# A change to a kernel

A Trainium2 kernel in raw Bass. Each change is traced through the code before it is run; then its result is given, and at the end why.

## The inputs

The reference program's inputs, by name, type and shape:

~~~text
x: float32 [32, 64, 512]
ctx_4096: float32 [32, 64, 512]
L0_xattn_Wq: float32 [64, 64]
L0_xattn_bq: float32 [64]
L0_xattn_Wk: float32 [64, 64]
L0_xattn_bk: float32 [64]
L0_xattn_Wv: float32 [64, 64]
L0_xattn_bv: float32 [64]
L0_xattn_Wo: float32 [64, 64]
L0_xattn_bo: float32 [64]
L0_ffn_w_gate: float32 [1376, 512]
L0_ffn_w_up: float32 [1376, 512]
L0_ffn_w_down: float32 [512, 1376]
L0_ffn_s_gate: float32 [1]
L0_ffn_s_up: float32 [1]
L0_ffn_s_down: float32 [1]
L1_xattn_Wq: float32 [512, 64]
L1_xattn_Wk: float32 [512, 64]
L1_xattn_Wv: float32 [512, 64]
L1_xattn_Wo: float32 [64, 512]
L1_xattn_bo: float32 [64]
L1_xattn_g: float32 [1, 64, 1]
L1_ffn_W: float32 [512, 512]
L1_ffn_b: float32 [512]
L1_ffn_A: float32 [512, 32]
L1_ffn_Bmat: float32 [32, 512]
L1_ffn_LiMEs: float32 [8, 32]
~~~

## The kernel

This version passes the check below. Parts that the changes do not touch are left out, as marked.

~~~python
import math
from contextlib import ExitStack
import concourse.bass as bass
from concourse import mybir
from concourse.alu_op_type import AluOpType as ALU
F32, F16, BF16 = mybir.dt.float32, mybir.dt.float16, mybir.dt.bfloat16
ACT = mybir.ActivationFunctionType
X = mybir.AxisListType.X
P = 128
D = 64
L = 512
HEADS = L // D
NC = L // P
BATCHES = 32
TILES = BATCHES * D // P
HALF = (slice(0, D), slice(D, P))
# ... lines 17 to 24 left out
LN_SCALE = 24
CTX0 = 80 * (TILES // 2)
def chunk(ap, c, n=P):
    return ap[:, c * n:(c + 1) * n]
def exists(i, n):
    return not isinstance(i, int) or 0 <= i < n
def wait(eng, sem, value):
    if not isinstance(value, int) or value > 0:
        eng.wait_ge(sem, value)
# ... lines 34 to 53 left out
class Scope:
    def __init__(self, nc, ctx, tag):
        self.nc, self.ctx, self.tag = nc, ctx, tag
    def sb(self, name, shape, dt=F32):
        return self.ctx.enter_context(self.nc.sbuf_tensor(f"{self.tag}_{name}", shape, dt))
    def ps(self, name, shape, dt=F32):
        return self.ctx.enter_context(self.nc.psum_tensor(f"{self.tag}_{name}", shape, dt))
# ... lines 61 to 73 left out
def row_rstd(k, n, start):
    r = k.rs
    def on_vector(dve):
        start(dve)
        dve.tensor_scalar(r.v[:, :], k.mv[:, :, 1], EPS, None, ALU.add).then_inc(r.v_ok, 1)
        dve.wait_ge(r.y_ok, n + 1)
# ... lines 80 to 87 left out
    def on_scalar(act):
        act.wait_ge(r.v_ok, n + 1)
        act.activation(r.ln[:, :], r.v[:, :], ACT.Ln).then_inc(r.ln_ok, 1)
        act.wait_ge(r.ln_ok, n + 1)
        act.activation(r.y[:, :], r.ln[:, :], ACT.Exp, scale=-0.5).then_inc(r.y_ok, 1)
    return on_vector, on_scalar
def setup(nc, a, k):
    with ExitStack() as ctx:
# ... lines 96 to 101 left out
        psW = s.ps("psW", [P, 512])
# ... lines 103 to 123 left out
        def _(act):
            act.dma_start(brow[0:1, 0, :], a["bq0"].unsqueeze(0)).then_inc(k.b_in, 16)
            act.dma_start(brow[0:1, 1, :], a["bk0"].unsqueeze(0)).then_inc(k.b_in, 16)
            for n, w in enumerate((a["Wq0"], a["Wk0"], a["Wv0"], a["Wo0"])):
                for h in range(2):
                    act.dma_start(w_two[HALF[h], n, :], w).then_inc(w_in, 16)
            for h in range(2):
                act.dma_start(k.bv2[HALF[h], :], a["bv0"].unsqueeze(1)).then_inc(w_in, 16)
                act.dma_start(k.bo2[HALF[h], :], a["bo0"].unsqueeze(1)).then_inc(w_in, 16)
# ... lines 133 to 135 left out
            for h in range(2):
                act.activation(k.wT0[HALF[h], :, h * D:(h + 1) * D],
                               psW[0:D, :].rearrange("p (n m) -> p n m", n=4)[:, :, h * D:(h + 1) * D],
                               ACT.Copy).then_inc(wT_ok, 1)
# ... lines 140 to 154 left out
        def _(dve):
            consts = ((k.ones, 1.0), (k.ones32, 1.0), (k.bias_rows[0], 0.0), (k.bias_rows[1], 0.0),
                      (k.bias_rows[2], 0.0), (k.blk, 0.0), (k.m_round, ROUND), (k.m_minus, -ROUND),
                      (k.half_ln, 0.5 * LN_SCALE * math.log(2.0)))
# ... lines 159 to 161 left out
            for h in range(2):
                dve.memset(k.blk[HALF[h], h * D:(h + 1) * D], 1.0).then_inc(const_ok, 1)
            dve.wait_ge(ident_ok, 2)
            dve.tensor_copy(k.ident16[:, :], k.ident[:, :]).then_inc(const_ok, 1)
# ... lines 166 to 198 left out
        def _(pe):
            pe.wait_ge(ident_ok, 1)
            pe.wait_ge(w_in, 16 * 12)
            for n in range(4):
                mm = pe.transpose(chunk(psW, n)[0:D, :], w_two[:, n, :], k.ident[:, :])
            mm.then_inc(w_ps, 1)
def later_loads(nc, a, k):
    late = k.late
    loads = [(late.brow[0:1, :], a["b1"].unsqueeze(0))]
    for h in range(2):
        loads.append((k.bo1[HALF[h], :], a["bo1"].unsqueeze(1)))
        loads.append((k.g8[HALF[h], :], a["g1"].rearrange("a d b -> (a d) b")))
# ... lines 211 to 262 left out
def later_weights(s, k, ps):
# ... lines 264 to 268 left out
    def on_scalar(act):
        for n, w in enumerate((k.wq_hi, k.wk_hi)):
            act.wait_ge(tr, 2 + n)
            act.activation(w[:, :], ps[n][:, :], ACT.Copy).then_inc(out1, 1)
        act.activation(k.A_hi[:, :, :], late.A4[:, :, :], ACT.Copy, scale=W_SCALE).then_inc(out1, 1)
        for i in range(NC):
            act.wait_ge(tr, 5 + i)
            act.activation(k.WT_hi[:, i, :], ps[WT_BANK[i]][:, :], ACT.Copy, scale=W_SCALE).then_inc(out1, 1)
    def on_vector(dve):
        dve.wait_ge(tr, 1)
        dve.tensor_copy(late.wo1T[:, :, :], ps[6][:, 0:NC * D].rearrange("p (n m) -> p n m", n=NC)).then_inc(out0, 1)
        for n, (hi, lo) in enumerate(((k.wq_hi, k.wq_lo), (k.wk_hi, k.wk_lo))):
            dve.wait_ge(out1, n + 1)
            dve.tensor_tensor(lo[:, :], ps[n][:, :], hi[:, :], ALU.subtract).then_inc(out0, 1)
        dve.wait_ge(tr, 4)
        for r in range(2):
            for b, rows in enumerate(HALF):
                dve.tensor_scalar(k.wv_wo[rows, r:HEADS:2, b * D:(b + 1) * D],
                                  ps[2 + r][0:D, :].rearrange("p (h m) -> p h m", h=HEADS)[:, r:HEADS:2, :],
# ... lines 288 to 291 left out
        for i in range(NC):
            dve.wait_ge(out1, 4 + i)
            dve.scalar_tensor_tensor(out=k.WT_lo[:, i, :], in0=ps[WT_BANK[i]][:, :], scalar=W_SCALE,
                                     in1=k.WT_hi[:, i, :], op0=ALU.mult, op1=ALU.subtract).then_inc(out0, 1)
    def on_tensor(pe):
        for c in range(NC):
            mm = pe.transpose(ps[6][:, c * D:(c + 1) * D], chunk(late.wo1, c), k.ident[0:D, 0:D])
        mm.then_inc(tr, 1)
        for n in range(2):
            for c in range(NC):
                mm = pe.transpose(chunk(ps[n], c), late.wdup[:, n, c, :], k.ident[:, :])
            mm.then_inc(tr, 1)
        pe.wait_ge(out0, 1)
        for h in range(HEADS):
            r = HALF[h % 2]
            mm = pe.matmul(ps[2 + h % 2][0:D, h * D:(h + 1) * D], late.wv1[r, h // 2, :], late.wo1T[r, h // 2, :],
                           start=True, stop=True)
        mm.then_inc(tr, 1)
        for i in range(NC):
            if i == 3:
                pe.wait_ge(out0, 2)
            for o in range(NC):
                mm = pe.transpose(chunk(ps[WT_BANK[i]], o), late.w_nat[:, o, i * P:(i + 1) * P], k.ident[:, :])
            mm.then_inc(tr, 1)
    return on_vector, on_scalar, on_tensor, out0, out1
def load_context0(sp, a, k, i, p):
# ... lines 318 to 320 left out
    for r in range(2):
        for b in range(2):
            sp.dma_start(k.ctx_h[p][HALF[r], b], par[i, r, :, b]).then_inc(k.ctx_in[p], 16)
def attention0(nc, a, k):
    with ExitStack() as ctx:
# ... lines 326 to 345 left out
        psQ, psK, psV, psS, psW, psO = (s.ps("ps" + n, [P, 512]) for n in "QKVSWO")
        (zero_ok, xn_ok, q_ps, k_ps, v_ps, s_ps, w_ps, o_ps, q_ok, k_ok, v_ok, mx_ok, sh_ok, ex_ok, sm_ok, rs_ok, pn_ok,
         wp_ok, x_ok, st_ok, mv_ok, ab_ok) = (s.sem(n) for n in (
             "zero_ok xn_ok q_ps k_ps v_ps s_ps w_ps o_ps q_ok k_ok v_ok mx_ok sh_ok ex_ok sm_ok rs_ok pn_ok "
# ... lines 350 to 402 left out
        def _(dve):
# ... lines 404 to 406 left out
            def step(i, p, j):
# ... lines 408 to 415 left out
                if exists(u, TILES):
                    dve.wait_ge(o_ps, u + 1)
# ... lines 418 to 425 left out
                if exists(i, TILES):
# ... lines 427 to 429 left out
                    for r in range(2):
                        dve.tensor_copy(k_t[HALF[r], :, :, r, :],
                                        psK[HALF[r], :].rearrange("p (c b e) -> p b c e", b=2, e=D)).then_inc(k_ok, 1)
# ... lines 433 to 442 left out
        def _(act):
# ... lines 444 to 450 left out
            def step(i, p, j, weights=False):
                t, u = i - 1, i - 2
                if exists(t, TILES):
                    act.wait_ge(sh_ok, t + 1)
                    wait(act, pn_ok, t)
                    act.activation(ex[:, :], sh[:, :], ACT.Exp, scale=D ** -0.5).then_inc(ex_ok, 1)
                weight_sum(i, 0, weights)
                if exists(i, TILES):
                    act.wait_ge(q_ps, i + 1)
                    act.activation(q_t[:, :], psQ[:, :], ACT.Copy).then_inc(q_ok, 1)
                    act.wait_ge(v_ps, i + 1)
                    act.wait_ge(zero_ok, 3)
                    for r in range(2):
                        act.activation(v_h[p][HALF[r], :, :, r, :],
                                       psV[HALF[r], :].rearrange("p (b c e) -> p b c e", b=2, e=D), ACT.Identity,
                                       bias=k.bv2[HALF[r], :]).then_inc(v_ok, 1)
                weight_sum(i, 1, weights)
                if exists(t, TILES):
                    act.wait_ge(w_ps, t + 1)
                    act.activation(wp[:, :], psW[:, :], ACT.Copy).then_inc(wp_ok, 1)
                weight_sum(i, 2, weights)
                if exists(u, TILES):
                    act.wait_ge(mv_ok, u + 2)
                    hold(act, ab_ok, u, k.passed)
                    act.activation(dump[:, :], k.x[:, u, :], ACT.Abs, scale=-1.0, bias=k.mv[:, u, 0:1],
# ... lines 476 to 488 left out
        def _(pe):
            def step(i, p, j):
                t = i - 1
                if exists(i, TILES):
# ... lines 493 to 495 left out
                    for c in range(NC):
                        mm = pe.matmul(chunk(psQ, c), chunk(xn[p], c), k.wT0[:, 0, :], start=False, stop=True,
                                       skip_group_check=True)
# ... lines 499 to 502 left out
                    for c in range(NC):
                        mm = pe.matmul(chunk(psK, c), chunk(ctx_n[p], c), k.wT0[:, 1, :], start=False,
                                       stop=True, skip_group_check=True)
# ... lines 506 to 509 left out
                if exists(t, TILES):
                    pe.wait_ge(pn_ok, t + 1)
                    for c in range(NC):
                        mm = pe.matmul(chunk(psW, c), chunk(pn, c), k.wT0[:, 3, :], start=True, stop=True)
                    mm.then_inc(w_ps, 1)
                if exists(i, TILES):
# ... lines 516 to 518 left out
                    for c in range(NC):
                        for b in range(2):
                            mm = pe.matmul(psS[HALF[b], c * P:(c + 1) * P], q_t[:, c * P + b * D:c * P + b * D + D],
                                           k_t[:, b, c, :, :], start=True, stop=True)
                    mm.then_inc(s_ps, 1)
                if exists(t, TILES):
# ... lines 525 to 527 left out
                    for c in range(NC):
                        for b in range(2):
                            mm = pe.matmul(psO[HALF[b], c * P:(c + 1) * P], wp[:, c * P + b * D:c * P + b * D + D],
                                           v_h[1 - p][:, b, c, :, :], start=True, stop=True)
                    mm.then_inc(o_ps, 1)
            sweep(pe, step, TILES, 1)
def ternary_weights(nc, a, k):
    with ExitStack() as ctx:
# ... lines 536 to 542 left out
        ps = [s.ps(f"ps{i}", [P, 512]) for i in range(8)]
        psT, psM = ps[0:6], ps[7]
# ... lines 545 to 547 left out
        vec_w, act_w, pe_w, out0, out1 = later_weights(s, k, ps)
# ... lines 549 to 577 left out
        def _(act):
# ... lines 579 to 581 left out
            for m in ON_ACT:
                n, w = pieces[m]
                act.activation(w, w, ACT.Identity, scale=inv[:, n:n + 1], bias=k.m_round[:, :]).then_inc(q1_act, 1)
# ... lines 585 to 654 left out
def feed_forward(nc, a, k):
    with ExitStack() as ctx:
# ... lines 657 to 674 left out
        psG = [s.ps(f"psG{i}", [P, 512]) for i in range(3)]
        psU = [s.ps(f"psU{i}", [P, 512]) for i in range(3)]
        psD = [s.ps(f"psD{p}", [P, 512]) for p in range(2)]
        (y_ok, yr_ok, xq_ok, g_ps, u_ps, r1_ok, r2_ok, h_ok, gm_ok, gd_ok, gi_ok, qs_ok, os_ok, hr_ok, hq_ok, pad_ok, d_ps, x_ok,
         st_ok, mv_ok) = (s.sem(n) for n in (
             "y_ok yr_ok xq_ok g_ps u_ps r1_ok r2_ok h_ok gm_ok gd_ok gi_ok qs_ok os_ok hr_ok hq_ok pad_ok d_ps x_ok "
# ... lines 681 to 710 left out
        def _(dve):
            def quantise(i):
                wait(dve, yr_ok, i)
                dve.tensor_scalar(y, k.x[:, i, :], k.mv[:, i, 0:1], k.s4[:, i:i + 1], ALU.subtract,
                                  ALU.mult).then_inc(y_ok, 1)
                dve.wait_ge(y_ok, i + 1)
# ... lines 717 to 721 left out
            def result(u):
                dve.wait_ge(d_ps, u + 1)
                dve.scalar_tensor_tensor(out=k.x[:, u, :], in0=psD[u % 2][:, :], scalar=os_[u % 4][:, :], in1=k.x[:, u, :],
                                         op0=ALU.mult, op1=ALU.add).then_inc(x_ok, 1)
# ... lines 726 to 754 left out
            for i in range(TILES + 3):
                u = i - 3
                for n in range(NB):
# ... lines 758 to 761 left out
                    if n == 0 and 0 <= u:
                        result(u)
# ... lines 764 to 768 left out
        def _(act):
            def gate(i, n):
                w = FFB[n][1] - FFB[n][0]
                act.wait_ge(g_ps, NB * i + n + 1)
                act.activation(r1[n][:, 0:w], psG[n][:, 0:w], ACT.Relu, scale=k.sg[:, i:i + 1]).then_inc(r1_ok, 1)
# ... lines 774 to 815 left out
def key_side(nc, a, k):
    with ExitStack() as ctx:
# ... lines 818 to 828 left out
        psK = [s.ps(f"psK{i}", [P, 2, 512]) for i in range(2)]
        psT = [s.ps(f"psT{b}", [P, 512]) for b in range(2)]
        psG = s.ps("psG", [P, 512])
        psM = s.ps("psM", [P, 512])
# ... lines 833 to 850 left out
        def _(dve):
# ... lines 852 to 867 left out
            def matrix(t):
                dve.wait_ge(rl_ok, t + 1)
                dve.wait_ge(m_ps, t + 1)
                dve.tensor_tensor(k.M[:, 2 * t:2 * t + 2, :, :], psM[:, :].rearrange("p (c b d) -> p b c d", b=2, d=D),
# ... lines 872 to 891 left out
        def _(act):
            def transposed(t):
                act.wait_ge(c_ps, t + 1)
                wait(act, g_ps, NC * (t - 1))
                act.activation(cT[t % 2][:, :, :].rearrange("p a b -> p (a b)"), psM[:, :], ACT.Copy).then_inc(cT_ok, 1)
# ... lines 897 to 907 left out
            for t in range(TILES + 1):
                for c in range(NC):
                    if t < TILES and c < NC - 1:
                        act.wait_ge(t_ps, 2 * NC * t + 2 * c + 1)
                        wait(act, g_ps, NC * (t - 1) + c + 1)
                        act.activation(eT[0][:, c, :], psT[0][:, :], ACT.Copy).then_inc(eT_act, 1)
                    if t + 1 + (c + 1) // NC < TILES:
                        exponentials(t + 1 + (c + 1) // NC, (c + 1) % NC)
                    if c == 0 and t > 0:
                        act.wait_ge(g_ps, NC * t)
                        wait(act, m_ps, t - 1)
                        act.activation(gT[:, :], psG[:, :], ACT.Copy).then_inc(gT_ok, 1)
                    if c == 1 and t + 1 < TILES:
                        transposed(t + 1)
        @block.tensor
        def _(pe):
            def context(t):
                pe.wait_ge(lo_ok, t + 1)
                wait(pe, M_ok, t - 2)
                for c in range(NC):
                    mm = pe.transpose(chunk(psM, c), chunk(cf[t % 2], c), k.ident[:, :])
                mm.then_inc(c_ps, 1)
            def keys(t, c):
                pe.wait_ge(lo_ok, t + 1)
                wait(pe, ek_ok, 2 * NC * t + 2 * c - 2)
                products = ((k.wk_hi, cs_hi[t % 2]), (k.wk_hi, cs_lo[t % 2]), (k.wk_lo, cs_hi[t % 2]))
                for n, (w, x) in enumerate(products):
                    for b in range(2):
                        mm = pe.matmul(psK[c % 2][:, b, :], w[HALF[b], c * P:(c + 1) * P], x[HALF[b], :],
                                       start=n == 0, stop=n == 2)
                mm.then_inc(k_ps, 1)
            def turn(t, j, b):
                pe.wait_ge(ek_ok, 2 * NC * t + 2 * NC)
                if b == 0 and j > 0:
                    pe.wait_ge(eT_act, (NC - 1) * t + j)
                else:
                    wait(pe, eT_dve, 5 * t - 1 if b == 0 else 5 * t + j)
                for c in range(NC):
                    mm = pe.transpose(chunk(psT[b], c), chunk(ek[t % 2][b][:, c, :], j), k.ident[:, :])
                mm.then_inc(t_ps, 1)
            def gather(t, j):
                if j == 0:
                    pe.wait_ge(cT_ok, t + 1)
                    wait(pe, gT_ok, t)
                if j < NC - 1:
                    pe.wait_ge(eT_act, (NC - 1) * t + j + 1)
                pe.wait_ge(eT_dve, 5 * t + j + 1 + j // (NC - 1))
                for b in range(2):
                    mm = pe.matmul(psG[HALF[b], :], cT[t % 2][:, j, b * D:(b + 1) * D], eT[b][:, j, :], start=j == 0,
                                   stop=j == NC - 1)
                mm.then_inc(g_ps, 1)
            def matrix(t):
                pe.wait_ge(gT_ok, t + 1)
                pe.wait_ge(cT_ok, min(t + 3, TILES))
                wait(pe, M_ok, t)
                for n in range(HEADS):
                    mm = pe.matmul(chunk(psM, n // 2)[HALF[n % 2], :], gT[:, n * D:(n + 1) * D], k.wv_wo[:, n, :],
                                   start=True, stop=True)
                mm.then_inc(m_ps, 1)
            for c in range(NC + 1):
                keys(c // NC, c % NC)
                if c == 0:
                    context(0)
            for t in range(TILES + 1):
                for c in range(NC):
                    if t + 1 + (c + 1) // NC < TILES:
                        keys(t + 1 + (c + 1) // NC, (c + 1) % NC)
                    if t < TILES:
                        turn(t, c, 0)
                        turn(t, c, 1)
                    if c > 0 and t < TILES:
                        gather(t, c - 1)
                    if c == 0 and t > 0:
                        gather(t - 1, NC - 1)
                    if c == 1 and t + 1 < TILES:
                        context(t + 1)
                    if c == 2 and t > 0:
                        matrix(t - 1)
def query_side(nc, a, k):
    with ExitStack() as ctx:
        s = Scope(nc, ctx, "query")
        gbo = s.sb("gbo", [P, 1])
        nmean = s.sb("nmean", [P, TILES])
        xn = s.sb("xn", [P, L])
        xs_hi = [s.sb(f"xs_hi{p}", [P, L], F16) for p in range(2)]
        xs_lo = [s.sb(f"xs_lo{p}", [P, L], F16) for p in range(2)]
        mq = [s.sb(f"mq{p}", [P, 2, 32], BF16) for p in range(2)]
        mT = [s.sb(f"mT{p}", [D, P], BF16) for p in range(2)]
        eq = [s.sb(f"eq{i}", [P, 2 * HEADS, D]) for i in range(3)]
# ... lines 997 to 1003 stand in the diff
        inv = s.sb("inv", [P, L])
        z = s.sb("z", [P, L])
# ... lines 1006 to 1012 stand in the diff
             "init_ok xn_ok hi_ok lo_ok q_ps mq_ok r_ps mT_ok f_ps eq_ok lq_ok rq_ok qn_ok x_ps qT_ok o_ps "
             "y_ok sq_ok ss_ps ln_ok inv_ok z_ok x_ok st_ok mv_ok").split())
        vec_x, act_x = row_rstd(k, 2, lambda e: None)
        block = s.block()
        SLOTS = TILES * NC
        LAST = SLOTS + 8
        def is_slot(g):
            return 0 <= g < SLOTS
        def is_tile(t):
            return 0 <= t < TILES
        @block.vector
        def _(dve):
            def low(t):
                dve.wait_ge(hi_ok, t + 1)
                wait(dve, q_ps, NC * (t - 1))
                dve.tensor_tensor(xs_lo[t % 2][:, :], xn[:, :], xs_hi[t % 2][:, :], ALU.subtract).then_inc(lo_ok, 1)
            def queries_max(g):
                dve.wait_ge(q_ps, g + 1)
                wait(dve, r_ps, g - 1)
                dve.tensor_reduce(mq[g % 2][:, :, 0:HEADS], psQ[g % 2][:, :, :].rearrange("p b (h d) -> p b h d", d=D), X,
                                  ALU.max, negate=True).then_inc(mq_ok, 1)
            def sums(g):
                dve.wait_ge(eq_ok, g + 1)
                wait(dve, rq_ok, g)
                dve.tensor_reduce(lq[:, :], eq[g % 3][:, :, :], X, ALU.add).then_inc(lq_ok, 1)
                dve.wait_ge(lq_ok, g + 1)
                wait(dve, qn_ok, g - 1)
                dve.reciprocal(rq[g % 2][:, :], lq[:, :]).then_inc(rq_ok, 1)
            def normalised(u):
                dve.wait_ge(inv_ok, u + 1)
                wait(dve, x_ok, u)
                dve.scalar_tensor_tensor(out=z[:, :], in0=inv[:, :], scalar=1e12, in1=y[:, :], op0=ALU.min,
                                         op1=ALU.mult).then_inc(z_ok, 1)
            def stats(u):
                dve.wait_ge(x_ok, u + 1)
                wait(dve, mv_ok, u)
                dve.bn_stats(six[:, :], k.x[:, u, :]).then_inc(st_ok, 1)
                dve.wait_ge(st_ok, u + 1)
                dve.bn_aggr(k.mv[:, u, :], six[:, :]).then_inc(mv_ok, 1)
            for p in range(2):
                dve.memset(mq[p][:, :, :], 0.0).then_inc(init_ok, 1)
            dve.tensor_scalar(nmean[:, :], k.mv[:, :, 0], -1.0, None, ALU.mult).then_inc(init_ok, 1)
            dve.tensor_tensor(gbo[:, :], k.g8[:, :], k.bo1[:, :], ALU.mult).then_inc(init_ok, 1)
            dve.wait_ge(init_ok, 4)
            vec_x(dve)
            low(0)
            for g in range(LAST):
                t, c = g // NC, g % NC
                if is_slot(g):
                    queries_max(g)
                if c == 1 and is_tile(t - 3):
                    stats(t - 3)
                if c == 2 and is_tile(t + 1):
                    low(t + 1)
                if c == 3 and is_tile(t - 2):
                    normalised(t - 2)
                if is_slot(g - 1):
                    sums(g - 1)
            stats(TILES - 1)
        @block.gpsimd
        def _(pool):
            def normed(t):
                wait(pool, lo_ok, t)
                wait(pool, hi_ok, t)
                pool.tensor_scalar(xn[:, :], k.x[:, t, :], nmean[:, t:t + 1], k.rstd[:, t:t + 1], ALU.add,
                                   ALU.mult).then_inc(xn_ok, 1)
            def high(t):
                pool.wait_ge(xn_ok, t + 1)
                wait(pool, q_ps, NC * (t - 1))
                pool.tensor_scalar(xs_hi[t % 2][:, :], xn[:, :], 1.0, 0.0, ALU.mult, ALU.add).then_inc(hi_ok, 1)
            pool.wait_ge(k.rs.rstd_ok, 3)
            normed(0)
            high(0)
            for g in range(LAST):
                t, c = g // NC, g % NC
                if c == 0 and is_tile(t + 1):
                    normed(t + 1)
                if c == 1 and is_tile(t + 1):
                    high(t + 1)
                if c == 3 and is_tile(t - 2):
                    u = t - 2
                    pool.wait_ge(z_ok, u + 1)
                    pool.tensor_tensor(k.x[:, u, :], k.x[:, u, :], z[:, :], ALU.add).then_inc(x_ok, 1)
                if is_slot(g - 1):
                    m = g - 1
                    pool.wait_ge(rq_ok, m + 1)
                    wait(pool, x_ps, m - 1)
                    pool.tensor_tensor(qn[m % 2][:, :, :], eq[m % 3][:, :, :],
                                       rq[m % 2][:, :].unsqueeze(2).broadcast_to([P, 2 * HEADS, D]),
                                       ALU.mult).then_inc(qn_ok, 1)
        @block.scalar
        def _(act):
            def exponentials(g):
                act.wait_ge(f_ps, g + 1)
                wait(act, qn_ok, g - 2)
# ... lines 1108 to 1124 stand in the diff
                act.activation(sq[:, :], psF[:, :], ACT.Square, bias=k.bo1[:, :]).then_inc(sq_ok, 1)
# ... lines 1126 to 1132 stand in the diff
                act.activation(inv[:, :], ln[:, :], ACT.Exp, scale=-0.5, bias=k.half_ln[:, :]).then_inc(inv_ok, 1)
            act.wait_ge(init_ok, 4)
            act_x(act)
            for g in range(LAST):
# ... lines 1137 to 1153 stand in the diff
                t, c = g // NC, g % NC
                pe.wait_ge(lo_ok, t + 1)
                wait(pe, eq_ok, g - 1)
                products = ((xs_hi[t % 2], k.wq_hi), (xs_lo[t % 2], k.wq_hi), (xs_hi[t % 2], k.wq_lo))
                for n, (x, w) in enumerate(products):
                    for b in range(2):
                        mm = pe.matmul(psQ[g % 2][:, b, :], x[HALF[b], c * P:(c + 1) * P], w[HALF[b], :], start=n == 0,
                                       stop=n == 2, skip_group_check=True)
                mm.then_inc(q_ps, 1)
# ... lines 1163 to 1169 stand in the diff
                    rows = slice(32 * b, 32 * b + 32)
                    mm = pe.matmul(psQ[g % 2][:, b, :], mT[g % 2][rows, :], k.ind[rows, :], start=False, stop=True,
                                   skip_group_check=True)
                mm.then_inc(f_ps, 1)
            def turn(g):
                pe.wait_ge(qn_ok, g + 1)
                wait(pe, qT_ok, g)
                for b in range(2):
                    for j in range(NC):
                        mm = pe.transpose(psX[:, b, j * P:(j + 1) * P],
# ... lines 1180 to 1212 stand in the diff
    with ExitStack() as ctx:
        s = Scope(nc, ctx, "proj")
        x_s = [s.sb(f"x_s{p}", [P, L]) for p in range(2)]
        x_hi = [s.sb(f"x_hi{p}", [P, NC, P], F16) for p in range(2)]
        x_lo = [s.sb(f"x_lo{p}", [P, NC, P], F16) for p in range(2)]
        psT = [s.ps(f"psT{i}", [P, 512]) for i in range(2)]
        psH = [s.ps(f"psH{i}", [P, 512]) for i in range(2)]
        psZ = [s.ps(f"psZ{i}", [P, 512]) for i in range(2)]
        t_ps, xs_ok, xhi_ok, xlo_ok, z_ps, z_ok, h_ps, hs_ok, x_ok = (s.sem(n) for n in (
            "t_ps xs_ok xhi_ok xlo_ok z_ps z_ok h_ps hs_ok x_ok").split())
        vec_x, act_x = row_rstd(k, 3, lambda e: None)
        block = s.block()
        @block.scalar
        def _(act):
            def high(i, p):
                act.wait_ge(t_ps, i + 1)
                wait(act, h_ps, i - 1)
                act.activation(x_hi[p][:, :, :].rearrange("p a b -> p (a b)"), psT[p][:, :], ACT.Copy).then_inc(xhi_ok, 1)
            def step(i, p, j):
                if exists(i + 1, TILES):
                    high(i + 1, 1 - p)
                hold(act, z_ps, i + 1, k.passed)
                act.activation(k.zT[:, i, :], psZ[p][:, 0:P], ACT.Copy, scale=1.0 / W_SCALE).then_inc(z_ok, 1)
            act_x(act)
            high(0, 0)
            sweep(act, step, TILES, 0)
        @block.vector
        def _(dve):
            def normed(i, p):
                wait(dve, t_ps, i - 1)
                dve.tensor_scalar(x_s[p][:, :], k.x[:, i, :], k.mv[:, i, 0:1], k.rstd[:, bass.ds(i, 1)], ALU.subtract,
                                  ALU.mult).then_inc(xs_ok, 1)
            def low(i, p):
                dve.wait_ge(xhi_ok, i + 1)
                dve.tensor_tensor(x_lo[p][:, :, :].rearrange("p a b -> p (a b)"), psT[p][:, :],
                                  x_hi[p][:, :, :].rearrange("p a b -> p (a b)"), ALU.subtract).then_inc(xlo_ok, 1)
            def step(i, p, j):
                if exists(i + 1, TILES):
                    low(i + 1, 1 - p)
                if exists(i + 2, TILES):
                    normed(i + 2, p)
                dve.wait_ge(h_ps, i + 1)
                dve.tensor_scalar(k.Hs[:, i, :], psH[p][:, 0:EXPERTS], 1.0 / W_SCALE, None, ALU.mult).then_inc(hs_ok, 1)
                dve.scalar_tensor_tensor(out=k.x[:, i, :], in0=psH[p][:, :], scalar=1.0 / W_SCALE, in1=k.x[:, i, :],
                                         op0=ALU.mult, op1=ALU.add).then_inc(x_ok, 1)
            vec_x(dve)
            normed(0, 0)
            normed(1, 1)
            low(0, 0)
            sweep(dve, step, TILES, 0)
        @block.tensor
        def _(pe):
            def up(i, p):
                pe.wait_ge(xs_ok, i + 1)
                wait(pe, xlo_ok, i - 1)
                for c in range(NC):
                    mm = pe.transpose(chunk(psT[p], c), chunk(x_s[p], c), k.ident[:, :])
                mm.then_inc(t_ps, 1)
            def step(i, p, j):
                if exists(i + 1, TILES):
                    up(i + 1, 1 - p)
                pe.wait_ge(xlo_ok, i + 1)
                wait(pe, z_ok, i - 1)
                parts = ((k.A_hi, x_hi[p]), (k.A_lo, x_hi[p]), (k.A_hi, x_lo[p]))
                for m, (w, xT) in enumerate(parts):
                    for c in range(NC):
                        mm = pe.matmul(psZ[p][:, 0:P], w[:, c, :], xT[:, c, :], start=m == 0 and c == 0,
                                       stop=m == 2 and c == NC - 1)
                mm.then_inc(z_ps, 1)
                wait(pe, x_ok, i - 1)
                pe.matmul(psH[p][:, :], k.ones[:, :], k.bias_rows[2][:, :], start=True, stop=False)
                parts = ((x_hi[p], k.WT_hi), (x_hi[p], k.WT_lo), (x_lo[p], k.WT_hi))
                for m, (xT, w) in enumerate(parts):
                    for c in range(NC):
                        mm = pe.matmul(psH[p][:, :], xT[:, c, :], w[:, c, :], start=False,
                                       stop=m == 2 and c == NC - 1)
                mm.then_inc(h_ps, 1)
            up(0, 0)
            sweep(pe, step, TILES, 0)
def experts(nc, a, k):
    TE = [P, TILES, EXPERTS]
    with ExitStack() as ctx:
# ... lines 1295 to 1307 left out
        psA = s.ps("psA", [P, 512])
        psB = s.ps("psB", [P, 512])
        psP = s.ps("psP", [P, 4, 512])
        psD = [psA, psB, s.ps("psD2", [P, 512]), s.ps("psD3", [P, 512])]
# ... lines 1312 to 1392 left out
        def _(act):
# ... lines 1394 to 1396 left out
            act.activation(w[:, :, :], u[:, :, :], ACT.Exp, scale=-2.0).then_inc(act_ok, 1)
            for q in range(4):
                act.wait_ge(zp_ok, q + 1)
                act.activation(zs[:, :].rearrange("p (g q n) -> p q g n", q=4, n=P)[:, q],
                               zp[:, :].rearrange("p (g q n) -> p q g n", q=4, n=P)[:, q], ACT.Copy).then_inc(zs_ok, 1)
# ... lines 1402 to 1408 left out
        def _(pe):
# ... lines 1410 to 1418 left out
            for q in range(4):
                mm = pe.transpose(chunk(psB, q), wf[:, 4 * q:4 * q + 4, :].rearrange("p a b -> p (a b)"), k.ident[:, :])
# ... lines 1421 to 1429 left out
            for n, t in enumerate(order):
# ... lines 1431 to 1433 left out
                pe.matmul(psD[n % 4][:, :], chunk(zs, t), k.bm_parts[:, :], start=True, stop=True).then_inc(d_ps, 1)
def program(nc, a):
    with ExitStack() as ctx:
# ... lines 1437 to 1442 left out
        k.rs.v, k.rs.ln, k.rs.y, k.rs.t = (s.sb("rs_" + n, [P, TILES]) for n in ("v", "ln", "y", "t"))
        k.rs.v_ok, k.rs.ln_ok, k.rs.y_ok, k.rs.t_ok, k.rs.rstd_ok = (
            s.sem("rs_" + n) for n in ("v_ok", "ln_ok", "y_ok", "t_ok", "rstd_ok"))
# ... lines 1446 to 1448 left out
        k.ident16 = s.sb("ident16", [P, P], BF16)
# ... lines 1450 to 1453 left out
        k.blk = s.sb("blk", [P, P])
# ... lines 1455 to 1500 left out
        with ExitStack() as ctx_c:
            c = Scope(nc, ctx_c, "all")
            k.M = c.sb("M", [P, BATCHES, NC, D])
# ... lines 1504 to 1529 left out
~~~

## The check

Each version is built for the chip and then run in the instruction-level simulator with its race detector on. The run must end, and the outputs must be finite and agree with the reference within bounds. A version can fail by a data race, a semaphore race, a deadlock, NaN or inf, wrong values, a read of memory that it has not written, or a refusal by the build. The simulator fills memory that was never written with NaN and refuses most reads of bytes that still belong to an earlier tile.

## Change 1, to the kernel above

~~~diff
--- before.py
+++ after.py
@@ -997,7 +997,7 @@
         lq = s.sb("lq", [P, 2 * HEADS])
         rq = [s.sb(f"rq{p}", [P, 2 * HEADS]) for p in range(2)]
         qn = [s.sb(f"qn{p}", [P, 2 * HEADS, D]) for p in range(2)]
-        qT = [s.sb(f"qT{p}", [P, 2 * NC, L]) for p in range(2)]
+        qT = [s.sb(f"qT{p}", [P, 2 * NC, P]) for p in range(2)]
         y = s.sb("y", [P, L])
         sq = s.sb("sq", [P, L])
         ln = s.sb("ln", [P, L])
@@ -1006,7 +1006,8 @@
         six = s.sb("six", [P, 6])
         psQ = [s.ps(f"psQ{i}", [P, 2, 512]) for i in range(2)]
         psX = s.ps("psX", [P, 2, 512])
-        psR = s.ps("psR", [D, P], BF16)
+        psN = s.ps("psN", [P, 512])
+        psR = psN[0:D, 0:D].bitcast(BF16)
         psF = s.ps("psF", [P, 512])
         (init_ok, xn_ok, hi_ok, lo_ok, q_ps, mq_ok, r_ps, mT_ok, f_ps, eq_ok, lq_ok, rq_ok, qn_ok, x_ps, qT_ok, o_ps,
          y_ok, sq_ok, ss_ps, ln_ok, inv_ok, z_ok, x_ok, st_ok, mv_ok) = (s.sem(n) for n in (
@@ -1108,17 +1109,16 @@
                 act.activation(eq[g % 3][:, :, :].rearrange("p h d -> p (h d)"), psQ[g % 2][:, :, :].rearrange("p b n -> p (b n)"),
                                ACT.Exp).then_inc(eq_ok, 1)
             def transposed(g):
-                t, c = g // NC, g % NC
                 act.wait_ge(x_ps, g + 1)
-                wait(act, o_ps, t - 1)
-                act.activation(qT[t % 2][:, :, c * P:(c + 1) * P], psX[:, :, :].rearrange("p b (j n) -> p (b j) n", n=P),
+                wait(act, o_ps, g - 1)
+                act.activation(qT[g % 2][:, :, :].rearrange("p j n -> p (j n)"), psX[:, :, :].rearrange("p b n -> p (b n)"),
                                ACT.Copy).then_inc(qT_ok, 1)
             def shift(g):
                 act.wait_ge(r_ps, g + 1)
                 wait(act, f_ps, g - 1)
-                act.activation(mT[g % 2][:, :], psR[:, :], ACT.Copy).then_inc(mT_ok, 1)
+                act.activation(mT[g % 2][:, :], psR, ACT.Copy).then_inc(mT_ok, 1)
             def result(u):
-                act.wait_ge(o_ps, u + 1)
+                act.wait_ge(o_ps, NC * u + NC)
                 wait(act, z_ok, u)
                 act.activation(y[:, :], psF[:, :], ACT.Identity, scale=k.g8[:, :], bias=gbo[:, :]).then_inc(y_ok, 1)
                 wait(act, ss_ps, u)
@@ -1126,7 +1126,7 @@
             def norm_ln(u):
                 act.wait_ge(ss_ps, u + 1)
                 wait(act, inv_ok, u)
-                act.activation(ln[:, :], psF[:, :], ACT.Ln, scale=2.0 ** LN_SCALE).then_inc(ln_ok, 1)
+                act.activation(ln[:, :], psN[:, :], ACT.Ln, scale=2.0 ** LN_SCALE).then_inc(ln_ok, 1)
             def norm_inv(u):
                 act.wait_ge(ln_ok, u + 1)
                 wait(act, z_ok, u)
@@ -1137,17 +1137,16 @@
                 t, c = g // NC, g % NC
                 if is_slot(g - 1):
                     exponentials(g - 1)
+                if is_tile(t - 2) and c == 0:
+                    result(t - 2)
+                if is_tile(t - 2) and c == 1:
+                    norm_ln(t - 2)
                 if is_slot(g - 3):
                     transposed(g - 3)
                 if is_slot(g):
                     shift(g)
-                if is_tile(t - 2):
-                    if c == 0:
-                        result(t - 2)
-                    if c == 1:
-                        norm_ln(t - 2)
-                    if c == 2:
-                        norm_inv(t - 2)
+                if is_tile(t - 2) and c == 2:
+                    norm_inv(t - 2)
         @block.tensor
         def _(pe):
             def queries(g):
@@ -1163,7 +1162,8 @@
             def shift(g):
                 pe.wait_ge(mq_ok, g + 1)
                 wait(pe, mT_ok, g)
-                pe.transpose(psR[:, :], mq[g % 2][:, :, :].rearrange("p b n -> p (b n)"), k.ident16[:, :]).then_inc(r_ps, 1)
+                wait(pe, ln_ok, (g - 1) // NC - 1)
+                pe.transpose(psR, mq[g % 2][:, :, :].rearrange("p b n -> p (b n)"), k.ident16[:, :]).then_inc(r_ps, 1)
             def fold(g):
                 pe.wait_ge(mT_ok, g + 1)
                 for b in range(2):
@@ -1180,33 +1180,30 @@
                                           qn[g % 2][:, b * HEADS + 2 * j:b * HEADS + 2 * j + 2, :].rearrange("p h d -> p (h d)"),
                                           k.ident[:, :])
                 mm.then_inc(x_ps, 1)
-            def out(t, j):
-                if j == 0:
-                    pe.wait_ge(qT_ok, NC * t + NC)
-                    wait(pe, ln_ok, t)
-                for b in range(2):
-                    mm = pe.matmul(psF[HALF[b], :], k.M[:, 2 * t + b, j, :], qT[t % 2][:, b * NC + j, :], start=j == 0,
-                                   stop=j == NC - 1)
-                if j == NC - 1:
-                    mm.then_inc(o_ps, 1)
+            def out(g):
+                t, c = g // NC, g % NC
+                pe.wait_ge(qT_ok, g + 1)
+                wait(pe, y_ok, t)
+                wait(pe, sq_ok, t)
+                for j in range(NC):
+                    for b in range(2):
+                        mm = pe.matmul(chunk(psF, c)[HALF[b], :], k.M[:, 2 * t + b, j, :], qT[g % 2][:, b * NC + j, :],
+                                       start=j == 0, stop=j == NC - 1, skip_group_check=True)
+                mm.then_inc(o_ps, 1)
             for g in range(LAST):
                 t, c = g // NC, g % NC
                 if is_slot(g):
                     queries(g)
                 if is_slot(g - 1):
                     fold(g - 1)
+                if c == 1 and is_tile(t - 2):
+                    pe.wait_ge(sq_ok, t - 1)
+                    wait(pe, mT_ok, min(g, SLOTS))
+                    pe.matmul(psN[:, :], k.blk[:, :], sq[:, :], start=True, stop=True).then_inc(ss_ps, 1)
                 if is_slot(g - 3):
                     turn(g - 3)
-                if c == 3 and is_tile(t - 1):
-                    out(t - 1, 0)
-                    out(t - 1, 1)
-                if c == 0 and is_tile(t - 2):
-                    out(t - 2, 2)
-                    out(t - 2, 3)
-                if c == 1 and is_tile(t - 2):
-                    pe.wait_ge(sq_ok, t - 1)
-                    pe.wait_ge(y_ok, t - 1)
-                    pe.matmul(psF[:, :], k.blk[:, :], sq[:, :], start=True, stop=True).then_inc(ss_ps, 1)
+                if is_slot(g - 4):
+                    out(g - 4)
                 if is_slot(g):
                     shift(g)
 def projection(nc, a, k):
~~~

### Trace

1. The hunks in order.
 - `qT` shrinks from `[P, 8, 512]` to `[P, 8, 128]` per buffer.
 - `psR` stops being its own PSUM tensor and becomes `psN[0:D, 0:D].bitcast(BF16)`; `psN` is a new full bank.
 - ACT `transposed` writes `qT[g % 2]` and waits `o_ps` at g-1. `shift` reads the `psR` view. `result` waits `o_ps` at 4u+4.
 - `norm_ln` reads `psN` instead of `psF`.
 - On ACT, `result` and `norm_ln` move ahead of `transposed` and `shift`.
 - PE `shift` gains a wait on `ln_ok`.
 - PE `out` now runs once per slot, into one 128-column chunk of `psF`, with waits on `qT_ok`, `y_ok` and `sq_ok`. The sum-of-squares matmul moves to `psN`, gains a wait on `mT_ok` and loses its `y_ok` wait.

2. Space and shapes. `psQ` takes 2×2 banks, `psX` 2, `psN` 1 and `psF` 1, which makes 8, all of PSUM. `qT` drops by 12 KiB per buffer, so SBUF use shrinks. 64 fp32 columns read as bf16 give `[64, 128]`. The transpose input `mq[g % 2]` flattens to `[128, 64]`, so its output is `[64, 128]` in bf16, equal to the input dtype, and `mT` is `[D, P]`. The Trainium skill's PSUM page has 2-byte transposes write aligned pairs at unit step; the run of 128 is even and starts at byte 0 of the bank, so every element lands at its own address. No printed line shows another `.bitcast` on a slice, so that call is unconfirmed.

3. Does the new `qT` layout keep the values? `psX[:, :, :]` flattened is (b, j, n), and `qT[g % 2]` flattened is (j', n) with j' = b·4+j, 1024 elements on each side. `out` reads `qT[g % 2][:, b * NC + j, :]`, `[128, 128]`, with `k.M[:, 2 * t + b, j, :]`, `[128, 64]`, giving `[64, 128]` for `chunk(psF, c)[HALF[b], :]`. This is the same product as before, cut into columns c·128 onward.

4. Do the start flags in `psF` harm each other? Within a slot, b=0 and b=1 touch different quadrants, and each chunk runs j=0..3 to the end before the next slot starts. A `start` in chunk 1 clears the written bits of the bank in those quadrants, but chunk 0 has finished accumulating and its data stays. PE matmuls complete in program order. No open sum is lost.

5. `qT` and `psX` reuse. `transposed(g)` overwrites the buffer last read by `out(g-2)`; `wait(act, o_ps, g - 1)` means that outs 0..g-2 are done. `out(g)` has `pe.wait_ge(qT_ok, g + 1)`. `turn` keeps `wait(pe, qT_ok, g)` against the read of `psX`. Slot 2 waits `o_ps` 1, slot 63 waits 62; both are exact.

6. `psF` between tiles: can `out(4t)` overwrite it while ACT still reads tile t-1? The two readers are the `y` activation and the `sq` activation, and `wait(pe, y_ok, t)` with `wait(pe, sq_ok, t)` covers both. For t=0 both are skipped, and nothing has read yet. In the other direction, `result(u)` waits `o_ps` 4u+4, the fourth slot of its tile. The removed `y_ok` wait before the squares matmul guarded an overwrite of `psF`, which no longer happens there.

7. `psN`, squares matmul against the previous shift read. At g=9 (u=0), shifts 0..8 have been issued on PE, and `wait(pe, mT_ok, min(g, SLOTS))` asks for 9, so ACT has read all nine. At g=65 and 69 the value is 64, the total. This side is covered.

8. `psN`, shift against the `norm_ln` read. At g=9, `shift(9)` follows the squares matmul of u=0 and waits `ln_ok` at (8//4)-1 = 1, exactly that read. At g=13, 12//4-1 = 2. At g=8, 7//4-1 = 0, skipped, and no squares matmul exists yet. At g=61 the value is 14, for u=13. The formula changes at the slot where the matmul falls.

9. Could the squares matmul overwrite `psN` before the previous `norm_ln` read ends? For u=1 at g=13, earlier shifts have waited `ln_ok` 1. The tail differs: u=15 at g=69 has no shift after slot 63, whose wait was 62//4-1 = 14, while `ln_ok` 15 is needed. The matmul waits `sq_ok` 16. That increment comes from `result(15)` on ACT at g=68, after `norm_inv(14)` at g=66 executed `act.wait_ge(ln_ok, u + 1)` with value 15. The order therefore holds through semaphores. u=14 at g=65 needs 14, already waited by `shift(61)`.

10. `sq` reuse: `wait(act, ss_ps, u)` precedes the next `sq` write, and PE waits `sq_ok` at t-1 = u+1. `psN` in `norm_ln` is read after `ss_ps` u+1, over all 512 columns and 128 partitions, all written by that matmul. No unwritten word is read. The last transpose's bytes are overwritten because the matmul has `start=True`.

11. Deadlock at iteration 4t, with u=t-2. PE runs `queries(4t)`, `fold(4t-1)`, `turn(4t-3)`, `out(4t-4)`, `shift(4t)`. `out(4t-4)` waits `y_ok` and `sq_ok` at t-1, from `result(t-2)` at ACT iteration 4t. ACT first needs `f_ps` 4t, from the fold just issued, and `o_ps` 4t-4, from `out(4t-5)` at PE iteration 4t-1. It also waits `z_ok` t-2: the vector engine's `normalised(t-3)` at iteration 4t-1, fed by `norm_inv(t-3)` at ACT iteration 4t-2. All of these lie behind. Had `result` stayed after `shift(4t)`, PE and ACT would wait on each other; the moved lines prevent that.

12. Iteration 4t+1. PE's squares matmul waits `mT_ok` 4t+1, from ACT `shift(4t)` one iteration back, which needs `r_ps` 4t+1 from PE `shift(4t)`, issued. Then `turn(4t-2)`, then `out(4t-3)`, which needs `transposed(4t-3)` from ACT iteration 4t. `shift(4t+1)` waits `ln_ok` t-1, from `norm_ln(t-2)`, which ACT runs after `exponentials(4t)` and before `transposed(4t-2)`. `exponentials(4t)` needs the fold already issued on PE. No cycle forms.

13. Tail. `out(63)` is issued at g=67, and `result(15)` at ACT g=68 wants `o_ps` 64. The squares matmul at g=69, `norm_ln` at 69, `norm_inv` at 70 and `normalised(15)` at 71 all fit under LAST = 72. `transposed(63)` at g=66 wants `o_ps` 62, from `out(61)` at PE g=65. Every total agrees.

14. Weighing. The riskiest new access is the shared bank `psN`, written by transposes and the squares matmul and read by two ACT instructions. `wait(pe, mT_ok, min(g, SLOTS))` and `wait(pe, ln_ok, (g - 1) // NC - 1)` order both directions, and the tail is ordered through `norm_inv`. The remaining doubt is the unprinted handling of the bitcast view. The forecast is that the version passes.

Verdict before the run: it passes the check (chance of passing: 88 in 100).

### Result

The version passed the check. It also gave the right result on a Trainium2 chip.

## Why change 1 passed

A near version deadlocked:

~~~text
DeadlockException: Deadlock detected!
simulate(): machine quiescent with 7 timeline(s) still parked — deadlock:
  Core 0: ACT waits for PE, PE waits for ACT.
  The program has branches, so an instruction said to be still to come may never run.
  Core 0: ACT is stuck at I-7657 (EventSemaphore, just before kernel.py:1119): query_r_ps (Sem212) is 8 and must be >= 9. PE I-8563 (Matmult, kernel.py:1166) would add 1, but PE is stuck at it; 55 more instructions would add to it.
[cut]
~~~

From that version to this one:

~~~diff
--- before.py
+++ after.py
@@ -1163,5 +1163,5 @@
                 pe.wait_ge(mq_ok, g + 1)
                 wait(pe, mT_ok, g)
-                wait(pe, ln_ok, g // NC - 1)
+                wait(pe, ln_ok, (g - 1) // NC - 1)
                 pe.transpose(psR, mq[g % 2][:, :, :].rearrange("p b n -> p (b n)"), k.ident16[:, :]).then_inc(r_ps, 1)
             def fold(g):
~~~

The change puts the shift transpose and the squares matmul in one bank, `psN`. `shift` must wait for `norm_ln`'s read there, but must not wait for a matmul that comes after it on PE. The line that keeps this right is `wait(pe, ln_ok, (g - 1) // NC - 1)`.

The squares matmul of tile u is issued at g = 4u+9, before `shift(g)` in that trip. At g=8 the line gives 7//4-1 = 0 and is skipped. At g=9 it gives 1, after the first squares matmul.

The near version has `g // NC - 1`, which is 1 at g=8. `ln_ok` reaches 1 only after `norm_ln(0)`, which waits `ss_ps`. The matmul that increments it stands at g=9, behind the parked `shift(8)`. ACT waits in its own `shift(8)` for `r_ps` 9 and never reaches `norm_ln(0)`.

The message agrees: `query_r_ps` is 8, must be >= 9, and the PE instruction that would add 1 is itself stuck. 8 + 1 + 55 = 64, the number of slots.

The deciding rule comes from the code: a wait must not need an increment that itself depends on work queued behind that wait on the same engine, as `ln_ok` 1 depends on the squares matmul behind `shift(8)`. The chip run also passed.

The trace in hindsight. Step 8 decided it: it evaluated the new wait at g=8 (0, skipped), 9 (1), 13 (2) and 61 (14), and tied the change of value to the slot of the matmul. Steps 11 and 12 then found no cycle between PE and ACT, and step 9 closed the tail through `norm_inv(14)`.



Step 2 left `.bitcast` on a slice open, since no other printed line uses it, and step 14 repeated that doubt. The result settles it: the build accepted the view and the values were right in the simulator and on the chip.

To carry over. When two uses come to share a PSUM bank and a wait is added between them, evaluate its index at the slot just before and at the slot where the other use is issued, and check that the awaited increment does not depend on work queued behind the wait.
